# A change to a kernel

A Trainium2 kernel in Tile for eight cores. Each change is traced through the code before it is run; then its result is given, and at the end why.

## The inputs

From the reference program:

~~~python
kernel_name = 'mk_xattn_ffn_d1_seqx_r8_deec02'
~~~

The reference program's inputs, by name, type and shape, before any split over the cores:

~~~text
x: bfloat16 [16, 64, 256]
ctx_512: bfloat16 [16, 64, 64]
L0_xattn_Wq: bfloat16 [2048, 256]
L0_xattn_w_kc_q: bfloat16 [16, 128, 192]
L0_xattn_w_kc_kv: bfloat16 [16, 128, 64]
L0_xattn_W_qr: bfloat16 [16, 192, 64]
L0_xattn_W_kr: bfloat16 [16, 64, 64]
L0_xattn_Wo: bfloat16 [256, 2048]
L0_ffn_router_w: bfloat16 [16, 256]
L0_ffn_expert_bias: bfloat16 [16]
L0_ffn_gate_proj: bfloat16 [16, 256, 224]
L0_ffn_up_proj: bfloat16 [16, 256, 224]
L0_ffn_down_proj: bfloat16 [16, 224, 256]
~~~

## The kernel

This version passes the check below.

~~~python
import ml_dtypes
import numpy as np
from concourse import mybir
BF = mybir.dt.bfloat16
F32 = mybir.dt.float32
ACT = mybir.ActivationFunctionType
ALU = mybir.AluOpType
AX = mybir.AxisListType
CORES = ("core_a", "core_b", "hbm")
E, I, H = 16, 224, 256
NCH = E * I // 128
def input_shard_spec():
    return {
        "x": (CORES, None, None),
        "ctx_512": (CORES, None, None),
        "L0_xattn_Wq": (CORES, None),
        "L0_xattn_w_kc_q": (CORES, None, None),
        "L0_xattn_w_kc_kv": (CORES, None, None),
        "L0_xattn_W_qr": (CORES, None, None),
        "L0_xattn_W_kr": (CORES, None, None),
        "L0_xattn_Wo": (None, CORES),
    }
def _tables():
    inv = 1.0 / 10000.0 ** (np.arange(0, 64, 2, dtype=np.float32) / 64)
    f = np.arange(64, dtype=np.float32)[:, None] * inv[None, :]
    sin = np.repeat(np.sin(f), 2, axis=-1)
    cos = np.repeat(np.cos(f), 2, axis=-1)
    sin_signed = np.concatenate([-sin[:, :32], sin[:, 32:]], axis=1)
    rope = np.concatenate([cos, sin_signed], axis=1).astype(np.float32)
    rope = np.concatenate([rope, rope], axis=0)
    ident = np.eye(128, dtype=np.float32)
    ones = np.kron(np.eye(2), np.ones((64, 64))).astype(np.float32)
    cst = np.concatenate([ident, ones], axis=1).astype(ml_dtypes.bfloat16)
    sel = np.zeros((16, E * I), np.float32)
    for e in range(E):
        sel[e, e * I:(e + 1) * I] = 1.0
    return rope, cst, sel.astype(ml_dtypes.bfloat16)
def kernel(tc, ins, outs):
    nc = tc.nc
    out = outs[0]
    rope_np, cst_np, sel_np = _tables()
    rope_d = nc.inline_tensor(rope_np, name="rope_tab")
    cst_d = nc.inline_tensor(cst_np, name="cst_tab")
    sel_d = nc.inline_tensor(sel_np, name="sel_tab")
    groups = [list(range(8))]
    from contextlib import ExitStack
    with ExitStack() as st:
        sb = st.enter_context(tc.tile_pool(name="sb", bufs=1))
        wq = sb.tile([128, 2, 256], BF, name="wq")
        wkcq = sb.tile([128, 2, 192], BF, name="wkcq")
        wqr = sb.tile([96, 2, 2, 64], BF, name="wqr")
        wkr = sb.tile([64, 2, 64], BF, name="wkr")
        wkv = sb.tile([128, 2, 64], BF, name="wkv")
        wo = sb.tile([128, 2, 256], BF, name="wo")
        x_sb = sb.tile([128, 256], BF, name="x_sb")
        kv = sb.tile([128, 2, 64], BF, name="kv")
        rope = sb.tile([128, 128], F32, name="rope")
        cst = sb.tile([128, 256], BF, name="cst")
        sel = sb.tile([16, E * I], BF, name="sel")
        rw = sb.tile([16, 256], BF, name="rw")
        bias = sb.tile([1, 16], BF, name="bias")
        gate = [sb.tile([128, 2, 4 * I], BF, name=f"gate{g}") for g in range(4)]
        up = [sb.tile([128, 2, 4 * I], BF, name=f"up{g}") for g in range(4)]
        down = [sb.tile([128, 7, 256], BF, name=f"down{g}") for g in range(4)]
        nc.sync.dma_start(wkcq[:], ins["L0_xattn_w_kc_q"].rearrange("h k q -> k h q"))
        nc.scalar.dma_start(wq[:], ins["L0_xattn_Wq"].rearrange("(h k) c -> k h c", h=2))
        nc.sync.dma_start(cst[:], cst_d[:, :])
        nc.scalar.dma_start(x_sb[:], ins["x"].rearrange("b s c -> (b s) c"))
        nc.sync.dma_start(wqr[:], ins["L0_xattn_W_qr"].rearrange("h (j p) r -> p h j r", p=96))
        nc.sync.dma_start(wkr[:], ins["L0_xattn_W_kr"].rearrange("h d r -> d h r"))
        nc.sync.dma_start(wo[:], ins["L0_xattn_Wo"].rearrange("(j p) k -> p j k", p=128))
        nc.sync.dma_start(wkv[:], ins["L0_xattn_w_kc_kv"].rearrange("h k d -> k h d"))
        for hh in range(2):
            nc.sync.dma_start(kv[hh * 64:(hh + 1) * 64, :, :], ins["ctx_512"].rearrange("b l d -> l b d"))
        nc.sync.dma_start(rope[:], rope_d[:, :])
        nc.sync.dma_start(rw[:], ins["L0_ffn_router_w"][:, :])
        nc.sync.dma_start(bias[:], ins["L0_ffn_expert_bias"].rearrange("(o e) -> o e", o=1))
        nc.sync.dma_start(sel[:], sel_d[:, :])
        gp, upj, dn = ins["L0_ffn_gate_proj"], ins["L0_ffn_up_proj"], ins["L0_ffn_down_proj"]
        for g in range(4):
            for t, src in ((gate[g], gp), (up[g], upj)):
                for j in range(2):
                    nc.sync.dma_start(
                        t[:, j, :].rearrange("p (e i) -> p e i", e=4),
                        src[4 * g:4 * g + 4].rearrange("e (p j) i -> p j e i", j=2)[:, j],
                    )
        dflat = dn.rearrange("e i h -> (e i) h")
        for g in range(4):
            nc.sync.dma_start(
                down[g][:], dflat[896 * g:896 * (g + 1), :].rearrange("(c p) h -> p c h", p=128)
            )
        ident, ones_bd = cst[:, 0:128], cst[:, 128:256]
        eps = sb.tile([128, 1], F32, name="eps")
        nc.vector.memset(eps[:], 1e-5)
        ones_row = sb.tile([1, 128], BF, name="ones_row")
        nc.vector.memset(ones_row[:], 1.0)
        bdk = sb.tile([128, 128], BF, name="bdk")
        nc.vector.memset(bdk[:], 0.0)
        bd = [sb.tile([128, 128], BF, name=f"bd{b}") for b in range(2)]
        for b in range(2):
            nc.vector.memset(bd[b][:], 0.0)
        m_mine = sb.tile([128, 2, 128], BF, name="m_mine")
        v_mine = sb.tile([128, 256], BF, name="v_mine")
        m_all = sb.tile([128, 8, 2, 128], BF, name="m_all")
        v_all = sb.tile([128, 8, 256], BF, name="v_all")
        o_mine = sb.tile([128, 256], BF, name="o_mine")
        o_all = sb.tile([128, 8, 256], BF, name="o_all")
        def layernorm(src, name):
            stats = sb.tile([128, 6], F32, name=name + "_st")
            mv = sb.tile([128, 2], F32, name=name + "_mv")
            nc.vector.bn_stats(stats[:], src)
            nc.vector.bn_aggr(mv[:], stats[:])
            rstd = sb.tile([128, 1], F32, name=name + "_rs")
            nc.scalar.activation(rstd[:], mv[:, 1:2], ACT.Ln, bias=eps[:], scale=1.0)
            nc.scalar.activation(rstd[:], rstd[:], ACT.Exp, scale=-0.5)
            xh = sb.tile([128, 256], BF, name=name + "_xh")
            nc.vector.tensor_scalar(xh[:], src, mv[:, 0:1], rstd[:], op0=ALU.subtract, op1=ALU.mult)
            return xh
        with tc.psum_pool(name="pa", bufs=1) as pa:
            pt_sb = sb.tile([96, 2, 2, 256], BF, name="pt_sb")
            for h in range(2):
                pt = pa.tile([96, 2, 256], F32, name=f"pt{h}", tag=f"pt{h}")
                for j in range(2):
                    nc.tensor.matmul(pt[:, j, :], wkcq[:, h, 96 * j:96 * j + 96], wq[:, h, :], start=True, stop=True)
                if h == 0:
                    nc.vector.tensor_copy(pt_sb[:, h], pt[:])
                else:
                    nc.scalar.copy(pt_sb[:, h], pt[:])
            wkrT = pa.tile([128, 64], BF, name="wkrT", tag="a0")
            nc.tensor.transpose(wkrT[:], wkr[:].rearrange("d h r -> d (h r)"), ident[0:64, 0:64])
            nc.vector.tensor_copy(bdk[0:64, 0:64], wkrT[0:64, :])
            nc.vector.tensor_copy(bdk[64:128, 64:128], wkrT[64:128, :])
            rt = pa.tile([128, 256], F32, name="rt", tag="a1")
            for h in range(2):
                for j in range(2):
                    nc.tensor.matmul(rt[64 * h:64 * h + 64, :], wqr[:, h, j, :], pt_sb[:, h, j, :], start=(j == 0), stop=(j == 1))
            rt_sb = sb.tile([128, 256], BF, name="rt_sb")
            nc.vector.tensor_copy(rt_sb[:], rt[:])
            mp = pa.tile([128, 2, 128], F32, name="mp", tag="a2")
            for j in range(2):
                nc.tensor.matmul(mp[:, j, :], rt_sb[:, 128 * j:128 * j + 128], bdk[:], start=True, stop=True)
            nc.vector.tensor_copy(m_mine[:], mp[:])
            woT = pa.tile([128, 2, 256], BF, name="woT", tag="a3")
            for h in range(2):
                for j in range(2):
                    nc.tensor.transpose(woT[:, h, 128 * j:128 * j + 128], wo[:, j, 128 * h:128 * h + 128], ident)
            woT_sb = sb.tile([128, 2, 256], BF, name="woT_sb")
            nc.scalar.copy(woT_sb[:], woT[:])
            vp = pa.tile([128, 256], F32, name="vp", tag="a0")
            for h in range(2):
                nc.tensor.matmul(vp[64 * h:64 * h + 64, :], wkv[:, h, :], woT_sb[:, h, :], start=True, stop=True)
            nc.scalar.copy(v_mine[:], vp[:])
            with tc.collective(replica_groups=groups, shared_outs=[m_all[:], v_all[:]], sems=2) as cc:
                s0, s1 = cc.sems
                n0 = cc.remote_dma_broadcast_einops(
                    m_all[:].rearrange("p r j d -> p r (j d)"), m_mine[:].rearrange("p j d -> p (j d)"),
                    remote_sem=s0, repeat="R p f -> S p R f")
                n1 = cc.remote_dma_broadcast_einops(v_all[:], v_mine[:], remote_sem=s1, repeat="R p f -> S p R f")
                cc.wait_inc(s0, n0, acquire=[m_all[:]])
                cc.wait_inc(s1, n1, acquire=[v_all[:]])
            xh1 = layernorm(x_sb[:], "ln1")
            xTp = pa.tile([128, 2, 128], BF, name="xTp", tag="a1")
            for j in range(2):
                nc.tensor.transpose(xTp[:, j, :], xh1[:, 128 * j:128 * j + 128], ident)
            xT = sb.tile([128, 2, 128], BF, name="xT")
            nc.vector.tensor_copy(xT[:], xTp[:])
            rc = sb.tile([128, 2, 64], F32, name="rc")
            rs = sb.tile([128, 2, 64], F32, name="rs")
            cosb = rope[:, 0:64].unsqueeze(1).broadcast_to([128, 2, 64])
            nc.vector.tensor_tensor(rc[:], kv[:], cosb, op=ALU.mult)
            for half in range(2):
                sinb = rope[:, 64 + 32 * half:96 + 32 * half].unsqueeze(1).broadcast_to([128, 2, 32])
                nc.vector.tensor_tensor(
                    rs[:, :, 32 * half:32 * half + 32], kv[:, :, 32 - 32 * half:64 - 32 * half], sinb, op=ALU.mult
                )
            for b in range(2):
                for hh in range(2):
                    sl = slice(64 * hh, 64 * hh + 64)
                    nc.vector.tensor_tensor(bd[b][sl, sl], rc[sl, b, :], rs[sl, b, :], op=ALU.add)
            bdT = [sb.tile([128, 128], BF, name=f"bdT{b}") for b in range(2)]
            for b in range(2):
                bp = pa.tile([128, 128], BF, name=f"bp{b}", tag="a2")
                nc.tensor.transpose(bp[:], bd[b][:], ident)
                nc.vector.tensor_copy(bdT[b][:], bp[:])
            rwT = sb.tile([128, 2, 16], BF, name="rwT")
            rwp = pa.tile([128, 2, 16], BF, name="rwp", tag="a3")
            for j in range(2):
                nc.tensor.transpose(rwp[:, j, :], rw[:].rearrange("e (p j) -> e j p", j=2)[:, j, :], ident[0:16, 0:16])
            nc.vector.tensor_copy(rwT[:], rwp[:])
            tT = sb.tile([128, 8, 128], BF, name="tT")
            for q in range(2):
                tp = pa.tile([128, 4, 128], F32, name=f"tp{q}", tag=f"pt{q}")
                for k in range(4):
                    for j in range(2):
                        nc.tensor.matmul(tp[:, k, :], m_all[:, 4 * q + k, j, :], xT[:, j, :], start=(j == 0), stop=(j == 1))
                if q == 0:
                    nc.vector.tensor_copy(tT[:, 4 * q:4 * q + 4, :], tp[:])
                else:
                    nc.scalar.copy(tT[:, 4 * q:4 * q + 4, :], tp[:])
            e_sb = sb.tile([128, 16, 64], BF, name="e_sb")
            eT = sb.tile([128, 8, 128], BF, name="eT")
            nmax = sb.tile([128, 16], F32, name="nmax")
            for q in range(2):
                sp = pa.tile([128, 4, 128], F32, name=f"sp{q}", tag=f"sp{q}")
                for k in range(4):
                    for b in range(2):
                        nc.tensor.matmul(
                            sp[64 * b:64 * b + 64, k, :], tT[:, 4 * q + k, 64 * b:64 * b + 64], bdT[b][:], start=True, stop=True
                        )
                nc.vector.tensor_reduce(
                    nmax[:, 8 * q:8 * q + 8], sp[:].rearrange("p k (h l) -> p (k h) l", h=2), axis=AX.X, op=ALU.max, negate=True
                )
                for hd in range(8):
                    nc.scalar.activation(
                        e_sb[:, 8 * q + hd, :], sp[:].rearrange("p k (h l) -> p (k h) l", h=2)[:, hd, :], ACT.Exp,
                        bias=nmax[:, 8 * q + hd:8 * q + hd + 1], scale=1.0,
                    )
                ep = pa.tile([128, 4, 128], BF, name=f"ep{q}", tag=f"a{q}")
                for k in range(4):
                    nc.tensor.transpose(
                        ep[:, k, :], e_sb[:, 8 * q + 2 * k:8 * q + 2 * k + 2, :].rearrange("p h l -> p (h l)"), ident
                    )
                nc.vector.tensor_copy(eT[:, 4 * q:4 * q + 4, :], ep[:])
            cT = sb.tile([128, 8, 128], BF, name="cT")
            for b in range(2):
                rhs = eT[:, :, 64 * b:64 * b + 64]
                smp = pa.tile([128, 8, 64], F32, name=f"smp{b}", tag=f"sp{b}")
                nc.tensor.matmul(smp[:], ones_bd, rhs, start=True, stop=True)
                rinv = sb.tile([128, 8, 64], F32, name=f"rinv{b}")
                nc.vector.reciprocal(rinv[:], smp[:])
                cp = pa.tile([128, 8, 64], F32, name=f"cp{b}", tag=f"pt{b}")
                nc.tensor.matmul(cp[:], bd[b][:], rhs, start=True, stop=True)
                nc.vector.tensor_tensor(cT[:, :, 64 * b:64 * b + 64], cp[:], rinv[:], op=ALU.mult)
            yp = pa.tile([128, 256], F32, name="yp", tag="a2")
            for k in range(8):
                nc.tensor.matmul(yp[:], cT[:, k, :], v_all[:, k, :], start=(k == 0), stop=(k == 7))
            x1 = sb.tile([128, 256], F32, name="x1")
            nc.vector.tensor_tensor(x1[:], yp[:], x_sb[:], op=ALU.add)
            xh2 = layernorm(x1[:], "ln2")
            x2p = pa.tile([128, 2, 128], BF, name="x2p", tag="a3")
            for j in range(2):
                nc.tensor.transpose(x2p[:, j, :], xh2[:].rearrange("t (p j) -> t j p", j=2)[:, j, :], ident)
            x2T = sb.tile([128, 2, 128], BF, name="x2T")
            nc.vector.tensor_copy(x2T[:], x2p[:])
            lp = pa.tile([128, 16], F32, name="lp", tag="a0")
            for j in range(2):
                nc.tensor.matmul(lp[:], x2T[:, j, :], rwT[:, j, :], start=(j == 0), stop=False)
            nc.tensor.matmul(lp[:], ones_row[:], bias[:], start=False, stop=True)
            lg = sb.tile([128, 16], F32, name="lg")
            nc.vector.tensor_copy(lg[:], lp[:])
            top = sb.tile([128, 8], F32, name="top")
            nc.vector.max(top[:], lg[:])
            nm = sb.tile([128, 1], F32, name="nm")
            nc.vector.tensor_scalar_mul(nm[:], top[:, 0:1], -1.0)
            ex = sb.tile([128, 16], F32, name="ex")
            nc.scalar.activation(ex[:], lg[:], ACT.Exp, bias=nm[:], scale=1.0)
            exm = sb.tile([128, 16], F32, name="exm")
            sm = sb.tile([128, 1], F32, name="sm")
            nc.vector.scalar_tensor_tensor(exm[:], lg[:], top[:, 3:4], ex[:], op0=ALU.is_ge, op1=ALU.mult, accum_out=sm[:])
            rsm = sb.tile([128, 1], F32, name="rsm")
            nc.vector.reciprocal(rsm[:], sm[:])
            wt = sb.tile([128, 16], BF, name="wt")
            nc.vector.tensor_scalar_mul(wt[:], exm[:], rsm[:])
            wtp = pa.tile([16, 128], BF, name="wtp", tag="a1")
            nc.tensor.transpose(wtp[:], wt[:], ident)
            wT = sb.tile([16, 128], BF, name="wT")
            nc.vector.tensor_copy(wT[:], wtp[:])
        with tc.psum_pool(name="pf", bufs=1) as pf, tc.tile_pool(name="fs", bufs=2) as fs:
            op = pf.tile([128, 256], F32, name="op")
            for k in range(7):
                gps = pf.tile([128, 4, 128], F32, name="gps", bufs=2)
                ups = pf.tile([128, 4, 128], F32, name="ups", bufs=2)
                wps = pf.tile([128, 4, 128], F32, name="wps", bufs=2)
                for w4, ps in ((gate, gps), (up, ups)):
                    for c in range(4):
                        ch = 4 * k + c
                        g, o = divmod(ch, 7)
                        for j in range(2):
                            nc.tensor.matmul(ps[:, c, :], w4[g][:, j, 128 * o:128 * o + 128], x2T[:, j, :], start=(j == 0), stop=(j == 1))
                for c in range(4):
                    ch = 4 * k + c
                    nc.tensor.matmul(wps[:, c, :], sel[:, 128 * ch:128 * ch + 128], wT[:], start=True, stop=True)
                sg = fs.tile([128, 4, 128], BF, name="sg")
                nc.scalar.activation(sg[:], gps[:], ACT.Silu)
                su = fs.tile([128, 4, 128], BF, name="su")
                nc.vector.tensor_tensor(su[:], ups[:], sg[:], op=ALU.mult)
                wb = fs.tile([128, 4, 128], BF, name="wb")
                nc.scalar.copy(wb[:], wps[:])
                aw = fs.tile([128, 4, 128], BF, name="aw")
                nc.vector.tensor_tensor(aw[:], su[:], wb[:], op=ALU.mult)
                for c in range(4):
                    ch = 4 * k + c
                    g, o = divmod(ch, 7)
                    nc.tensor.matmul(op[:], aw[:, c, :], down[g][:, o, :], start=(ch == 0), stop=(ch == NCH - 1))
            nc.vector.tensor_tensor(o_mine[:], op[:], x1[:], op=ALU.add)
        with tc.collective(replica_groups=groups, shared_outs=[o_all[:]], sems=1) as cc:
            (s2,) = cc.sems
            n2 = cc.remote_dma_broadcast_einops(o_all[:], o_mine[:], remote_sem=s2, repeat="R p f -> S p R f")
            cc.wait_inc(s2, n2, acquire=[o_all[:]])
        nc.sync.dma_start(out.rearrange("(r b) s c -> (b s) r c", r=8), o_all[:])
~~~

## The check

Each version is built for the chip and then run in the instruction-level simulator with its race detector on. The run must end, and the outputs must be finite and agree with the reference within bounds. A version can fail by a data race, a semaphore race, a deadlock, NaN or inf, wrong values, a read of memory that it has not written, or a refusal by the build. The simulator fills memory that was never written with NaN and refuses most reads of bytes that still belong to an earlier tile. Tile gives a tile its slot at its first write; tiles of one tag take their slots in the order in which the code first writes them, while other ready work may be reordered; a deadlock over slots is found when the kernel is built. The race detector takes semaphore waits and drains, with what follows from them, as order. Queue order serves between TensorE's matmuls and transposes, except in the row-tile case below; on another engine it does not order a compute instruction's write after an earlier compute instruction's read, whatever the distance. It also counts as data races, when nothing orders them, two engines on one PSUM bank and 32-partition quadrant, reads included; two matmuls from different row tiles of one tiling mode into one bank and quadrant; and two Pool instructions in which different Q7 cores both read or both write the same 16 partitions, the cores being counted from each operand's start partition. A wait on an engine's compute instruction covers its earlier compute instructions. Most reads of SBUF or PSUM bytes last written under another tensor's name are refused, padding included.

## Change 1, to the kernel above

~~~diff
--- before.py
+++ after.py
@@ -6,9 +6,9 @@
 ACT = mybir.ActivationFunctionType
 ALU = mybir.AluOpType
 AX = mybir.AxisListType
+ENG = mybir.EngineType
 CORES = ("core_a", "core_b", "hbm")
 E, I, H = 16, 224, 256
-NCH = E * I // 128
 def input_shard_spec():
     return {
         "x": (CORES, None, None),
@@ -28,24 +28,30 @@
     sin_signed = np.concatenate([-sin[:, :32], sin[:, 32:]], axis=1)
     rope = np.concatenate([cos, sin_signed], axis=1).astype(np.float32)
     rope = np.concatenate([rope, rope], axis=0)
-    ident = np.eye(128, dtype=np.float32)
-    ones = np.kron(np.eye(2), np.ones((64, 64))).astype(np.float32)
-    cst = np.concatenate([ident, ones], axis=1).astype(ml_dtypes.bfloat16)
-    sel = np.zeros((16, E * I), np.float32)
+    ident = np.eye(128, dtype=np.float32).astype(ml_dtypes.bfloat16)
+    sel = np.zeros((16, 4, 128), np.float32)
     for e in range(E):
-        sel[e, e * I:(e + 1) * I] = 1.0
-    return rope, cst, sel.astype(ml_dtypes.bfloat16)
+        sel[e, e // 4, 32 * (e % 4):32 * (e % 4) + 32] = 1.0
+    return rope, ident, sel.astype(ml_dtypes.bfloat16)
 def kernel(tc, ins, outs):
     nc = tc.nc
     out = outs[0]
-    rope_np, cst_np, sel_np = _tables()
+    rope_np, ident_np, sel_np = _tables()
     rope_d = nc.inline_tensor(rope_np, name="rope_tab")
-    cst_d = nc.inline_tensor(cst_np, name="cst_tab")
+    ident_d = nc.inline_tensor(ident_np, name="ident_tab")
     sel_d = nc.inline_tensor(sel_np, name="sel_tab")
     groups = [list(range(8))]
+    def after(later, earlier, reason):
+        tc.add_manual_dep(
+            later.ins, earlier.ins.name,
+            mybir.DependencyInfo(mybir.DependencyClass.Sync, mybir.DependencyReason.DATA), reason=reason,
+        )
     from contextlib import ExitStack
     with ExitStack() as st:
         sb = st.enter_context(tc.tile_pool(name="sb", bufs=1))
+        pp = st.enter_context(tc.psum_pool(name="pp", bufs=1))
+        def ps(shape, dt, bank, name):
+            return pp.tile(shape, dt, name=name, tag=f"bank{bank}")
         wq = sb.tile([128, 2, 256], BF, name="wq")
         wkcq = sb.tile([128, 2, 192], BF, name="wkcq")
         wqr = sb.tile([96, 2, 2, 64], BF, name="wqr")
@@ -55,57 +61,54 @@
         x_sb = sb.tile([128, 256], BF, name="x_sb")
         kv = sb.tile([128, 2, 64], BF, name="kv")
         rope = sb.tile([128, 128], F32, name="rope")
-        cst = sb.tile([128, 256], BF, name="cst")
-        sel = sb.tile([16, E * I], BF, name="sel")
+        ident_t = sb.tile([128, 128], BF, name="ident_t")
+        sel = sb.tile([16, 4, 128], BF, name="sel")
         rw = sb.tile([16, 256], BF, name="rw")
         bias = sb.tile([1, 16], BF, name="bias")
         gate = [sb.tile([128, 2, 4 * I], BF, name=f"gate{g}") for g in range(4)]
         up = [sb.tile([128, 2, 4 * I], BF, name=f"up{g}") for g in range(4)]
         down = [sb.tile([128, 7, 256], BF, name=f"down{g}") for g in range(4)]
-        nc.sync.dma_start(wkcq[:], ins["L0_xattn_w_kc_q"].rearrange("h k q -> k h q"))
-        nc.scalar.dma_start(wq[:], ins["L0_xattn_Wq"].rearrange("(h k) c -> k h c", h=2))
-        nc.sync.dma_start(cst[:], cst_d[:, :])
-        nc.scalar.dma_start(x_sb[:], ins["x"].rearrange("b s c -> (b s) c"))
-        nc.sync.dma_start(wqr[:], ins["L0_xattn_W_qr"].rearrange("h (j p) r -> p h j r", p=96))
-        nc.sync.dma_start(wkr[:], ins["L0_xattn_W_kr"].rearrange("h d r -> d h r"))
-        nc.sync.dma_start(wo[:], ins["L0_xattn_Wo"].rearrange("(j p) k -> p j k", p=128))
-        nc.sync.dma_start(wkv[:], ins["L0_xattn_w_kc_kv"].rearrange("h k d -> k h d"))
-        for hh in range(2):
-            nc.sync.dma_start(kv[hh * 64:(hh + 1) * 64, :, :], ins["ctx_512"].rearrange("b l d -> l b d"))
-        nc.sync.dma_start(rope[:], rope_d[:, :])
-        nc.sync.dma_start(rw[:], ins["L0_ffn_router_w"][:, :])
-        nc.sync.dma_start(bias[:], ins["L0_ffn_expert_bias"].rearrange("(o e) -> o e", o=1))
-        nc.sync.dma_start(sel[:], sel_d[:, :])
-        gp, upj, dn = ins["L0_ffn_gate_proj"], ins["L0_ffn_up_proj"], ins["L0_ffn_down_proj"]
-        for g in range(4):
-            for t, src in ((gate[g], gp), (up[g], upj)):
-                for j in range(2):
-                    nc.sync.dma_start(
-                        t[:, j, :].rearrange("p (e i) -> p e i", e=4),
-                        src[4 * g:4 * g + 4].rearrange("e (p j) i -> p j e i", j=2)[:, j],
-                    )
-        dflat = dn.rearrange("e i h -> (e i) h")
-        for g in range(4):
-            nc.sync.dma_start(
-                down[g][:], dflat[896 * g:896 * (g + 1), :].rearrange("(c p) h -> p c h", p=128)
-            )
-        ident, ones_bd = cst[:, 0:128], cst[:, 128:256]
-        eps = sb.tile([128, 1], F32, name="eps")
-        nc.vector.memset(eps[:], 1e-5)
-        ones_row = sb.tile([1, 128], BF, name="ones_row")
-        nc.vector.memset(ones_row[:], 1.0)
-        bdk = sb.tile([128, 128], BF, name="bdk")
-        nc.vector.memset(bdk[:], 0.0)
-        bd = [sb.tile([128, 128], BF, name=f"bd{b}") for b in range(2)]
-        for b in range(2):
-            nc.vector.memset(bd[b][:], 0.0)
+        ident = ident_t[:]
         m_mine = sb.tile([128, 2, 128], BF, name="m_mine")
         v_mine = sb.tile([128, 256], BF, name="v_mine")
         m_all = sb.tile([128, 8, 2, 128], BF, name="m_all")
         v_all = sb.tile([128, 8, 256], BF, name="v_all")
         o_mine = sb.tile([128, 256], BF, name="o_mine")
         o_all = sb.tile([128, 8, 256], BF, name="o_all")
-        def layernorm(src, name):
+        eps = sb.tile([128, 1], F32, name="eps")
+        ones_row = sb.tile([1, 128], BF, name="ones_row")
+        bd = [sb.tile([128, 128], BF, name=f"bd{b}") for b in range(2)]
+        junk = sb.tile([128, 512], BF, name="junk")
+        st.enter_context(tc.manual_schedule(engines={ENG.PE, ENG.Activation, ENG.DVE, ENG.SP}))
+        nc.sync.dma_start(wkcq[:], ins["L0_xattn_w_kc_q"].rearrange("h k q -> k h q"))
+        nc.scalar.dma_start(wq[:], ins["L0_xattn_Wq"].rearrange("(h k) c -> k h c", h=2))
+        for h in range(2):
+            nc.sync.dma_start(wqr[:, :, h, :], ins["L0_xattn_W_qr"][h].rearrange("(j p) r -> p j r", p=96))
+        nc.scalar.dma_start(ident_t[:], ident_d[:, :])
+        nc.sync.dma_start(wkr[:], ins["L0_xattn_W_kr"].rearrange("h d r -> d h r"))
+        nc.scalar.preload_act_table_set("natural_log_exp_and_others")
+        nc.sync.dma_start(wo[:], ins["L0_xattn_Wo"].rearrange("(j p) k -> p j k", p=128))
+        nc.sync.dma_start(wkv[:], ins["L0_xattn_w_kc_kv"].rearrange("h k d -> k h d"))
+        nc.sync.dma_start(x_sb[:], ins["x"].rearrange("b s c -> (b s) c"))
+        for hh in range(2):
+            nc.sync.dma_start(kv[hh * 64:(hh + 1) * 64, :, :], ins["ctx_512"].rearrange("b l d -> l b d"))
+        nc.sync.dma_start(rope[:], rope_d[:, :])
+        nc.sync.dma_start(rw[:], ins["L0_ffn_router_w"][:, :])
+        gp, upj, dn = ins["L0_ffn_gate_proj"], ins["L0_ffn_up_proj"], ins["L0_ffn_down_proj"]
+        def bulk(t, src, g):
+            return [nc.sync.dma_start(
+                t[g][:, :, e * I:(e + 1) * I], src[4 * g + e].rearrange("(p j) i -> p j i", j=2)) for e in range(4)]
+        nc.vector.memset(junk[:], 0.0)
+        nc.vector.memset(eps[:], 1e-5)
+        nc.vector.memset(ones_row[:], 1.0)
+        for b in range(2):
+            nc.gpsimd.memset(bd[b][:], 0.0)
+        def warm(n, name):
+            jp = ps([128, 512], F32, 7, name)
+            for _ in range(n):
+                nc.tensor.matmul(jp[:], junk[:, 0:128], junk[:], start=True, stop=True)
+        warm(6, "warm0")
+        def ln_stats(src, name):
             stats = sb.tile([128, 6], F32, name=name + "_st")
             mv = sb.tile([128, 2], F32, name=name + "_mv")
             nc.vector.bn_stats(stats[:], src)
@@ -113,186 +116,235 @@
             rstd = sb.tile([128, 1], F32, name=name + "_rs")
             nc.scalar.activation(rstd[:], mv[:, 1:2], ACT.Ln, bias=eps[:], scale=1.0)
             nc.scalar.activation(rstd[:], rstd[:], ACT.Exp, scale=-0.5)
+            return mv, rstd
+        def ln_apply(src, mv, rstd, name):
             xh = sb.tile([128, 256], BF, name=name + "_xh")
             nc.vector.tensor_scalar(xh[:], src, mv[:, 0:1], rstd[:], op0=ALU.subtract, op1=ALU.mult)
             return xh
-        with tc.psum_pool(name="pa", bufs=1) as pa:
-            pt_sb = sb.tile([96, 2, 2, 256], BF, name="pt_sb")
-            for h in range(2):
-                pt = pa.tile([96, 2, 256], F32, name=f"pt{h}", tag=f"pt{h}")
+        pt_sb = sb.tile([96, 2, 2, 256], BF, name="pt_sb")
+        pts = []
+        for h in range(2):
+            pt = ps([96, 2, 256], F32, 1 + h, f"pt{h}")
+            for j in range(2):
+                nc.tensor.matmul(pt[:, j, :], wkcq[:, h, 96 * j:96 * j + 96], wq[:, h, :], start=True, stop=True)
+            pts.append(pt)
+        wT_p = ps([128, 3, 128], BF, 0, "wT_p")
+        for j in range(2):
+            nc.tensor.transpose(wT_p[:, j, 0:96], wqr[:, j].rearrange("p h r -> p (h r)"), ident[0:96, 0:96])
+        nc.tensor.transpose(wT_p[:, 2, 0:64], wkr[:].rearrange("d h r -> d (h r)"), ident[0:64, 0:64])
+        wT_sb = sb.tile([128, 3, 128], BF, name="wT_sb")
+        nc.vector.tensor_copy(wT_sb[:, 0:2, 0:96], wT_p[:, 0:2, 0:96])
+        nc.vector.tensor_copy(wT_sb[:, 2, 0:64], wT_p[:, 2, 0:64])
+        nc.scalar.copy(pt_sb[:, 0], pts[0][:])
+        ap_ = ps([96, 4, 64], F32, 3, "ap_")
+        for h in range(2):
+            for j in range(2):
+                sl = slice(64 * h, 64 * h + 64)
+                nc.tensor.matmul(ap_[:, 2 * h + j, :], wT_sb[sl, j, 0:96], wT_sb[sl, 2, 0:64], start=True, stop=True)
+        nc.scalar.copy(pt_sb[:, 1], pts[1][:])
+        a_sb = sb.tile([96, 4, 64], BF, name="a_sb")
+        nc.vector.tensor_copy(a_sb[:], ap_[:])
+        woT = ps([128, 2, 256], BF, 5, "woT")
+        for h in range(2):
+            for j in range(2):
+                nc.tensor.transpose(woT[:, h, 128 * j:128 * j + 128], wo[:, j, 128 * h:128 * h + 128], ident)
+        mp = ps([128, 2, 128], F32, 4, "mp")
+        for h in range(2):
+            for jc in range(2):
+                for jq in range(2):
+                    nc.tensor.matmul(
+                        mp[:, jc, 64 * h:64 * h + 64], pt_sb[:, h, jq, 128 * jc:128 * jc + 128], a_sb[:, 2 * h + jq, :],
+                        start=(jq == 0), stop=(jq == 1))
+        m_ready = nc.vector.tensor_copy(m_mine[:], mp[:])
+        woT_sb = sb.tile([128, 2, 256], BF, name="woT_sb")
+        nc.scalar.copy(woT_sb[:], woT[:])
+        vp = ps([128, 256], F32, 6, "vp")
+        for h in range(2):
+            nc.tensor.matmul(vp[64 * h:64 * h + 64, :], wkv[:, h, :], woT_sb[:, h, :], start=True, stop=True)
+        nc.scalar.copy(v_mine[:], vp[:])
+        with tc.collective(replica_groups=groups, shared_outs=[m_all[:], v_all[:]], sems=2) as cc:
+            s0, s1 = cc.sems
+            n0 = cc.remote_dma_broadcast_einops(
+                m_all[:].rearrange("p r j d -> p r (j d)"), m_mine[:].rearrange("p j d -> p (j d)"),
+                remote_sem=s0, repeat="R p f -> S p R f")
+            n1 = cc.remote_dma_broadcast_einops(v_all[:], v_mine[:], remote_sem=s1, repeat="R p f -> S p R f")
+            cc.wait_inc(s0, n0, acquire=[m_all[:]])
+            cc.wait_inc(s1, n1, acquire=[v_all[:]])
+        for g in range(4):
+            loads = bulk(gate, gp, g) + bulk(up, upj, g)
+            if g == 0:
+                loads.append(nc.sync.dma_start(bias[:], ins["L0_ffn_expert_bias"].rearrange("(o e) -> o e", o=1)))
+                loads.append(nc.sync.dma_start(sel[:], sel_d[:, :, :]))
+            loads.append(nc.sync.dma_start(
+                down[g][:], dn[4 * g:4 * g + 4].rearrange("e (ii b) h -> (e ii) b h", b=7)))
+            for ld in loads:
+                after(ld, m_ready, "exchange first")
+        mv1, rstd1 = ln_stats(x_sb[:], "ln1")
+        xh1 = ln_apply(x_sb[:], mv1, rstd1, "ln1")
+        xTp = ps([128, 2, 128], BF, 0, "xTp")
+        for j in range(2):
+            nc.tensor.transpose(xTp[:, j, :], xh1[:, 128 * j:128 * j + 128], ident)
+        xT = sb.tile([128, 2, 128], BF, name="xT")
+        nc.scalar.copy(xT[:], xTp[:])
+        rc = sb.tile([128, 2, 64], F32, name="rc")
+        rs = sb.tile([128, 2, 64], F32, name="rs")
+        cosb = rope[:, 0:64].unsqueeze(1).broadcast_to([128, 2, 64])
+        nc.vector.tensor_tensor(rc[:], kv[:], cosb, op=ALU.mult)
+        for half in range(2):
+            sinb = rope[:, 64 + 32 * half:96 + 32 * half].unsqueeze(1).broadcast_to([128, 2, 32])
+            nc.vector.tensor_tensor(
+                rs[:, :, 32 * half:32 * half + 32], kv[:, :, 32 - 32 * half:64 - 32 * half], sinb, op=ALU.mult
+            )
+        for b in range(2):
+            for hh in range(2):
+                sl = slice(64 * hh, 64 * hh + 64)
+                nc.vector.tensor_tensor(bd[b][sl, sl], rc[sl, b, :], rs[sl, b, :], op=ALU.add)
+        bdT = sb.tile([128, 2, 128], BF, name="bdT")
+        bp = ps([128, 2, 128], BF, 3, "bp")
+        for b in range(2):
+            nc.tensor.transpose(bp[:, b, :], bd[b][:], ident)
+        nc.scalar.copy(bdT[:], bp[:])
+        rwT = sb.tile([128, 2, 16], BF, name="rwT")
+        rwp = ps([128, 2, 16], BF, 5, "rwp")
+        for j in range(2):
+            nc.tensor.transpose(rwp[:, j, :], rw[:].rearrange("e (p j) -> e j p", j=2)[:, j, :], ident[0:16, 0:16])
+        nc.vector.tensor_copy(rwT[:], rwp[:])
+        warm(6, "warm1")
+        tT = sb.tile([128, 8, 128], BF, name="tT")
+        for q in range(2):
+            tp = ps([128, 4, 128], F32, 1 + q, f"tp{q}")
+            for k in range(4):
                 for j in range(2):
-                    nc.tensor.matmul(pt[:, j, :], wkcq[:, h, 96 * j:96 * j + 96], wq[:, h, :], start=True, stop=True)
-                if h == 0:
-                    nc.vector.tensor_copy(pt_sb[:, h], pt[:])
-                else:
-                    nc.scalar.copy(pt_sb[:, h], pt[:])
-            wkrT = pa.tile([128, 64], BF, name="wkrT", tag="a0")
-            nc.tensor.transpose(wkrT[:], wkr[:].rearrange("d h r -> d (h r)"), ident[0:64, 0:64])
-            nc.vector.tensor_copy(bdk[0:64, 0:64], wkrT[0:64, :])
-            nc.vector.tensor_copy(bdk[64:128, 64:128], wkrT[64:128, :])
-            rt = pa.tile([128, 256], F32, name="rt", tag="a1")
-            for h in range(2):
-                for j in range(2):
-                    nc.tensor.matmul(rt[64 * h:64 * h + 64, :], wqr[:, h, j, :], pt_sb[:, h, j, :], start=(j == 0), stop=(j == 1))
-            rt_sb = sb.tile([128, 256], BF, name="rt_sb")
-            nc.vector.tensor_copy(rt_sb[:], rt[:])
-            mp = pa.tile([128, 2, 128], F32, name="mp", tag="a2")
-            for j in range(2):
-                nc.tensor.matmul(mp[:, j, :], rt_sb[:, 128 * j:128 * j + 128], bdk[:], start=True, stop=True)
-            nc.vector.tensor_copy(m_mine[:], mp[:])
-            woT = pa.tile([128, 2, 256], BF, name="woT", tag="a3")
-            for h in range(2):
-                for j in range(2):
-                    nc.tensor.transpose(woT[:, h, 128 * j:128 * j + 128], wo[:, j, 128 * h:128 * h + 128], ident)
-            woT_sb = sb.tile([128, 2, 256], BF, name="woT_sb")
-            nc.scalar.copy(woT_sb[:], woT[:])
-            vp = pa.tile([128, 256], F32, name="vp", tag="a0")
-            for h in range(2):
-                nc.tensor.matmul(vp[64 * h:64 * h + 64, :], wkv[:, h, :], woT_sb[:, h, :], start=True, stop=True)
-            nc.scalar.copy(v_mine[:], vp[:])
-            with tc.collective(replica_groups=groups, shared_outs=[m_all[:], v_all[:]], sems=2) as cc:
-                s0, s1 = cc.sems
-                n0 = cc.remote_dma_broadcast_einops(
-                    m_all[:].rearrange("p r j d -> p r (j d)"), m_mine[:].rearrange("p j d -> p (j d)"),
-                    remote_sem=s0, repeat="R p f -> S p R f")
-                n1 = cc.remote_dma_broadcast_einops(v_all[:], v_mine[:], remote_sem=s1, repeat="R p f -> S p R f")
-                cc.wait_inc(s0, n0, acquire=[m_all[:]])
-                cc.wait_inc(s1, n1, acquire=[v_all[:]])
-            xh1 = layernorm(x_sb[:], "ln1")
-            xTp = pa.tile([128, 2, 128], BF, name="xTp", tag="a1")
-            for j in range(2):
-                nc.tensor.transpose(xTp[:, j, :], xh1[:, 128 * j:128 * j + 128], ident)
-            xT = sb.tile([128, 2, 128], BF, name="xT")
-            nc.vector.tensor_copy(xT[:], xTp[:])
-            rc = sb.tile([128, 2, 64], F32, name="rc")
-            rs = sb.tile([128, 2, 64], F32, name="rs")
-            cosb = rope[:, 0:64].unsqueeze(1).broadcast_to([128, 2, 64])
-            nc.vector.tensor_tensor(rc[:], kv[:], cosb, op=ALU.mult)
-            for half in range(2):
-                sinb = rope[:, 64 + 32 * half:96 + 32 * half].unsqueeze(1).broadcast_to([128, 2, 32])
-                nc.vector.tensor_tensor(
-                    rs[:, :, 32 * half:32 * half + 32], kv[:, :, 32 - 32 * half:64 - 32 * half], sinb, op=ALU.mult
-                )
+                    nc.tensor.matmul(tp[:, k, :], m_all[:, 4 * q + k, j, :], xT[:, j, :], start=(j == 0), stop=(j == 1))
+            if q == 0:
+                nc.vector.tensor_copy(tT[:, 0:4, :], tp[:])
+            else:
+                nc.scalar.copy(tT[:, 4:8, :], tp[:])
+        e_sb = sb.tile([128, 16, 64], BF, name="e_sb")
+        en = sb.tile([128, 16, 64], BF, name="en")
+        eT = sb.tile([128, 8, 128], BF, name="eT")
+        nmax = sb.tile([128, 16], F32, name="nmax")
+        sums = sb.tile([128, 16], F32, name="sums")
+        rinv = sb.tile([128, 16], F32, name="rinv")
+        sub = sb.tile([128, 8, 64], F32, name="sub")
+        sps = []
+        for q in range(2):
+            sp = ps([128, 4, 128], F32, 4 + q, f"sp{q}")
+            for k in range(4):
+                for b in range(2):
+                    nc.tensor.matmul(
+                        sp[64 * b:64 * b + 64, k, :], tT[:, 4 * q + k, 64 * b:64 * b + 64], bdT[:, b, :], start=True, stop=True
+                    )
+            sps.append(sp[:].rearrange("p k (h l) -> p (k h) l", h=2))
+        nc.vector.tensor_reduce(nmax[:, 0:8], sps[0], axis=AX.X, op=ALU.max, negate=True)
+        nc.vector.tensor_reduce(nmax[:, 8:16], sps[1], axis=AX.X, op=ALU.max, negate=True)
+        for hd in range(8):
+            nc.scalar.activation(
+                e_sb[:, hd, :], sps[0][:, hd, :], ACT.Exp, bias=nmax[:, hd:hd + 1], scale=1.0, accum_out=sums[:, hd:hd + 1])
+        nc.vector.tensor_tensor(sub[:], sps[1], nmax[:, 8:16].unsqueeze(2).broadcast_to([128, 8, 64]), op=ALU.add)
+        nc.scalar.activation(e_sb[:, 8:16, :], sub[:], ACT.Exp)
+        def norm(q):
+            nc.vector.reciprocal(rinv[:, 8 * q:8 * q + 8], sums[:, 8 * q:8 * q + 8])
+            nc.vector.tensor_tensor(
+                en[:, 8 * q:8 * q + 8, :], e_sb[:, 8 * q:8 * q + 8, :],
+                rinv[:, 8 * q:8 * q + 8].unsqueeze(2).broadcast_to([128, 8, 64]), op=ALU.mult)
+        def tr(q):
+            ep = ps([128, 4, 128], BF, 3 * q, f"ep{q}")
+            for k in range(4):
+                nc.tensor.transpose(
+                    ep[:, k, :], en[:, 8 * q + 2 * k:8 * q + 2 * k + 2, :].rearrange("p h l -> p (h l)"), ident)
+            nc.scalar.copy(eT[:, 4 * q:4 * q + 4, :], ep[:])
+        norm(0)
+        tr(0)
+        nc.vector.tensor_reduce(sums[:, 8:16], e_sb[:, 8:16, :], axis=AX.X, op=ALU.add)
+        norm(1)
+        tr(1)
+        cT = sb.tile([128, 8, 128], BF, name="cT")
+        yp = ps([128, 256], F32, 6, "yp")
+        for q in range(2):
+            cp = ps([128, 4, 2, 64], F32, 1 + q, f"cp{q}")
             for b in range(2):
-                for hh in range(2):
-                    sl = slice(64 * hh, 64 * hh + 64)
-                    nc.vector.tensor_tensor(bd[b][sl, sl], rc[sl, b, :], rs[sl, b, :], op=ALU.add)
-            bdT = [sb.tile([128, 128], BF, name=f"bdT{b}") for b in range(2)]
-            for b in range(2):
-                bp = pa.tile([128, 128], BF, name=f"bp{b}", tag="a2")
-                nc.tensor.transpose(bp[:], bd[b][:], ident)
-                nc.vector.tensor_copy(bdT[b][:], bp[:])
-            rwT = sb.tile([128, 2, 16], BF, name="rwT")
-            rwp = pa.tile([128, 2, 16], BF, name="rwp", tag="a3")
-            for j in range(2):
-                nc.tensor.transpose(rwp[:, j, :], rw[:].rearrange("e (p j) -> e j p", j=2)[:, j, :], ident[0:16, 0:16])
-            nc.vector.tensor_copy(rwT[:], rwp[:])
-            tT = sb.tile([128, 8, 128], BF, name="tT")
-            for q in range(2):
-                tp = pa.tile([128, 4, 128], F32, name=f"tp{q}", tag=f"pt{q}")
-                for k in range(4):
+                nc.tensor.matmul(cp[:, :, b, :], bd[b][:], eT[:, 4 * q:4 * q + 4, 64 * b:64 * b + 64], start=True, stop=True)
+            dst = cT[:, 4 * q:4 * q + 4, :].rearrange("p k (b s) -> p k b s", b=2)
+            if q == 0:
+                nc.vector.tensor_copy(dst, cp[:])
+            else:
+                nc.scalar.copy(dst, cp[:])
+        for k in range(8):
+            nc.tensor.matmul(yp[:], cT[:, k, :], v_all[:, k, :], start=(k == 0), stop=(k == 7))
+        x1 = sb.tile([128, 256], F32, name="x1")
+        nc.vector.tensor_tensor(x1[:], yp[:], x_sb[:], op=ALU.add)
+        mv2, rstd2 = ln_stats(x1[:], "ln2")
+        xh2 = ln_apply(x1[:], mv2, rstd2, "ln2")
+        x2p = ps([128, 2, 128], BF, 0, "x2p")
+        for j in range(2):
+            nc.tensor.transpose(x2p[:, j, :], xh2[:].rearrange("t (p j) -> t j p", j=2)[:, j, :], ident)
+        x2T = sb.tile([128, 2, 128], BF, name="x2T")
+        nc.vector.tensor_copy(x2T[:], x2p[:])
+        lp = ps([128, 16], F32, 3, "lp")
+        for j in range(2):
+            nc.tensor.matmul(lp[:], x2T[:, j, :], rwT[:, j, :], start=(j == 0), stop=False)
+        nc.tensor.matmul(lp[:], ones_row[:], bias[:], start=False, stop=True)
+        top = sb.tile([128, 8], F32, name="top")
+        nc.vector.max(top[:], lp[:])
+        nm = sb.tile([128, 1], F32, name="nm")
+        nc.vector.tensor_scalar_mul(nm[:], top[:, 0:1], -1.0)
+        ex = sb.tile([128, 16], F32, name="ex")
+        nc.scalar.activation(ex[:], lp[:], ACT.Exp, bias=nm[:], scale=1.0)
+        nc.scalar.preload_act_table_set("silu_and_others")
+        exm = sb.tile([128, 16], F32, name="exm")
+        sm = sb.tile([128, 1], F32, name="sm")
+        nc.vector.scalar_tensor_tensor(exm[:], lp[:], top[:, 3:4], ex[:], op0=ALU.is_ge, op1=ALU.mult, accum_out=sm[:])
+        rsm = sb.tile([128, 1], F32, name="rsm")
+        nc.vector.reciprocal(rsm[:], sm[:])
+        wt = sb.tile([128, 16], BF, name="wt")
+        nc.vector.tensor_scalar_mul(wt[:], exm[:], rsm[:])
+        wT = sb.tile([16, 128], BF, name="wT")
+        wB = sb.tile([128, 4, 128], BF, name="wB")
+        units = [(g, bs) for g in range(4) for bs in (range(0, 4), range(4, 7))]
+        banks = [(1, 2), (4, 7), (0, 5)]
+        op = ps([128, 256], F32, 6, "op")
+        gu, aws = {}, {}
+        def gate_up(u):
+            g, bs = units[u]
+            pair = [ps([128, 4, 128], F32, banks[u % 3][s], f"gu{u}_{s}") for s in range(2)]
+            for s, w in enumerate((gate, up)):
+                wv = w[g][:].rearrange("p j (q b) -> p j q b", b=7)
+                for n, b in enumerate(bs):
                     for j in range(2):
-                        nc.tensor.matmul(tp[:, k, :], m_all[:, 4 * q + k, j, :], xT[:, j, :], start=(j == 0), stop=(j == 1))
-                if q == 0:
-                    nc.vector.tensor_copy(tT[:, 4 * q:4 * q + 4, :], tp[:])
-                else:
-                    nc.scalar.copy(tT[:, 4 * q:4 * q + 4, :], tp[:])
-            e_sb = sb.tile([128, 16, 64], BF, name="e_sb")
-            eT = sb.tile([128, 8, 128], BF, name="eT")
-            nmax = sb.tile([128, 16], F32, name="nmax")
-            for q in range(2):
-                sp = pa.tile([128, 4, 128], F32, name=f"sp{q}", tag=f"sp{q}")
-                for k in range(4):
-                    for b in range(2):
-                        nc.tensor.matmul(
-                            sp[64 * b:64 * b + 64, k, :], tT[:, 4 * q + k, 64 * b:64 * b + 64], bdT[b][:], start=True, stop=True
-                        )
-                nc.vector.tensor_reduce(
-                    nmax[:, 8 * q:8 * q + 8], sp[:].rearrange("p k (h l) -> p (k h) l", h=2), axis=AX.X, op=ALU.max, negate=True
-                )
-                for hd in range(8):
-                    nc.scalar.activation(
-                        e_sb[:, 8 * q + hd, :], sp[:].rearrange("p k (h l) -> p (k h) l", h=2)[:, hd, :], ACT.Exp,
-                        bias=nmax[:, 8 * q + hd:8 * q + hd + 1], scale=1.0,
-                    )
-                ep = pa.tile([128, 4, 128], BF, name=f"ep{q}", tag=f"a{q}")
-                for k in range(4):
-                    nc.tensor.transpose(
-                        ep[:, k, :], e_sb[:, 8 * q + 2 * k:8 * q + 2 * k + 2, :].rearrange("p h l -> p (h l)"), ident
-                    )
-                nc.vector.tensor_copy(eT[:, 4 * q:4 * q + 4, :], ep[:])
-            cT = sb.tile([128, 8, 128], BF, name="cT")
-            for b in range(2):
-                rhs = eT[:, :, 64 * b:64 * b + 64]
-                smp = pa.tile([128, 8, 64], F32, name=f"smp{b}", tag=f"sp{b}")
-                nc.tensor.matmul(smp[:], ones_bd, rhs, start=True, stop=True)
-                rinv = sb.tile([128, 8, 64], F32, name=f"rinv{b}")
-                nc.vector.reciprocal(rinv[:], smp[:])
-                cp = pa.tile([128, 8, 64], F32, name=f"cp{b}", tag=f"pt{b}")
-                nc.tensor.matmul(cp[:], bd[b][:], rhs, start=True, stop=True)
-                nc.vector.tensor_tensor(cT[:, :, 64 * b:64 * b + 64], cp[:], rinv[:], op=ALU.mult)
-            yp = pa.tile([128, 256], F32, name="yp", tag="a2")
-            for k in range(8):
-                nc.tensor.matmul(yp[:], cT[:, k, :], v_all[:, k, :], start=(k == 0), stop=(k == 7))
-            x1 = sb.tile([128, 256], F32, name="x1")
-            nc.vector.tensor_tensor(x1[:], yp[:], x_sb[:], op=ALU.add)
-            xh2 = layernorm(x1[:], "ln2")
-            x2p = pa.tile([128, 2, 128], BF, name="x2p", tag="a3")
-            for j in range(2):
-                nc.tensor.transpose(x2p[:, j, :], xh2[:].rearrange("t (p j) -> t j p", j=2)[:, j, :], ident)
-            x2T = sb.tile([128, 2, 128], BF, name="x2T")
-            nc.vector.tensor_copy(x2T[:], x2p[:])
-            lp = pa.tile([128, 16], F32, name="lp", tag="a0")
-            for j in range(2):
-                nc.tensor.matmul(lp[:], x2T[:, j, :], rwT[:, j, :], start=(j == 0), stop=False)
-            nc.tensor.matmul(lp[:], ones_row[:], bias[:], start=False, stop=True)
-            lg = sb.tile([128, 16], F32, name="lg")
-            nc.vector.tensor_copy(lg[:], lp[:])
-            top = sb.tile([128, 8], F32, name="top")
-            nc.vector.max(top[:], lg[:])
-            nm = sb.tile([128, 1], F32, name="nm")
-            nc.vector.tensor_scalar_mul(nm[:], top[:, 0:1], -1.0)
-            ex = sb.tile([128, 16], F32, name="ex")
-            nc.scalar.activation(ex[:], lg[:], ACT.Exp, bias=nm[:], scale=1.0)
-            exm = sb.tile([128, 16], F32, name="exm")
-            sm = sb.tile([128, 1], F32, name="sm")
-            nc.vector.scalar_tensor_tensor(exm[:], lg[:], top[:, 3:4], ex[:], op0=ALU.is_ge, op1=ALU.mult, accum_out=sm[:])
-            rsm = sb.tile([128, 1], F32, name="rsm")
-            nc.vector.reciprocal(rsm[:], sm[:])
-            wt = sb.tile([128, 16], BF, name="wt")
-            nc.vector.tensor_scalar_mul(wt[:], exm[:], rsm[:])
-            wtp = pa.tile([16, 128], BF, name="wtp", tag="a1")
-            nc.tensor.transpose(wtp[:], wt[:], ident)
-            wT = sb.tile([16, 128], BF, name="wT")
-            nc.vector.tensor_copy(wT[:], wtp[:])
-        with tc.psum_pool(name="pf", bufs=1) as pf, tc.tile_pool(name="fs", bufs=2) as fs:
-            op = pf.tile([128, 256], F32, name="op")
-            for k in range(7):
-                gps = pf.tile([128, 4, 128], F32, name="gps", bufs=2)
-                ups = pf.tile([128, 4, 128], F32, name="ups", bufs=2)
-                wps = pf.tile([128, 4, 128], F32, name="wps", bufs=2)
-                for w4, ps in ((gate, gps), (up, ups)):
-                    for c in range(4):
-                        ch = 4 * k + c
-                        g, o = divmod(ch, 7)
-                        for j in range(2):
-                            nc.tensor.matmul(ps[:, c, :], w4[g][:, j, 128 * o:128 * o + 128], x2T[:, j, :], start=(j == 0), stop=(j == 1))
-                for c in range(4):
-                    ch = 4 * k + c
-                    nc.tensor.matmul(wps[:, c, :], sel[:, 128 * ch:128 * ch + 128], wT[:], start=True, stop=True)
-                sg = fs.tile([128, 4, 128], BF, name="sg")
-                nc.scalar.activation(sg[:], gps[:], ACT.Silu)
-                su = fs.tile([128, 4, 128], BF, name="su")
-                nc.vector.tensor_tensor(su[:], ups[:], sg[:], op=ALU.mult)
-                wb = fs.tile([128, 4, 128], BF, name="wb")
-                nc.scalar.copy(wb[:], wps[:])
-                aw = fs.tile([128, 4, 128], BF, name="aw")
-                nc.vector.tensor_tensor(aw[:], su[:], wb[:], op=ALU.mult)
-                for c in range(4):
-                    ch = 4 * k + c
-                    g, o = divmod(ch, 7)
-                    nc.tensor.matmul(op[:], aw[:, c, :], down[g][:, o, :], start=(ch == 0), stop=(ch == NCH - 1))
-            nc.vector.tensor_tensor(o_mine[:], op[:], x1[:], op=ALU.add)
+                        nc.tensor.matmul(pair[s][:, n, :], wv[:, j, :, b], x2T[:, j, :], start=(j == 0), stop=(j == 1))
+            gu[u] = pair
+        def act(u):
+            g, bs = units[u]
+            n = len(bs)
+            gps, ups = gu[u]
+            sg = sb.tile([128, 4, 128], BF, name=f"sg{u}")
+            nc.scalar.activation(sg[:, 0:n], gps[:, 0:n], ACT.Silu)
+            su = sb.tile([128, 4, 128], BF, name=f"su{u}")
+            nc.vector.tensor_tensor(su[:, 0:n], ups[:, 0:n], sg[:, 0:n], op=ALU.mult)
+            aw = sb.tile([128, 4, 128], BF, name=f"aw{u}")
+            nc.vector.tensor_tensor(
+                aw[:, 0:n], su[:, 0:n], wB[:, g, :].unsqueeze(1).broadcast_to([128, n, 128]), op=ALU.mult)
+            aws[u] = aw
+        def down_mm(u):
+            g, bs = units[u]
+            for n, b in enumerate(bs):
+                nc.tensor.matmul(op[:], aws[u][:, n, :], down[g][:, b, :], start=(u == 0 and n == 0), stop=(u == 7 and n == 2))
+        gate_up(0)
+        wtp = ps([16, 128], BF, 3, "wtp")
+        nc.tensor.transpose(wtp[:], wt[:], ident)
+        nc.vector.tensor_copy(wT[:], wtp[:])
+        gate_up(1)
+        wps = ps([128, 4, 128], F32, 3, "wps")
+        for g in range(4):
+            nc.tensor.matmul(wps[:, g, :], sel[:, g, :], wT[:], start=True, stop=True)
+        nc.vector.tensor_copy(wB[:], wps[:])
+        for u in range(8):
+            act(u)
+            if u + 2 < 8:
+                gate_up(u + 2)
+            down_mm(u)
+        nc.vector.tensor_tensor(o_mine[:], op[:], x1[:], op=ALU.add)
         with tc.collective(replica_groups=groups, shared_outs=[o_all[:]], sems=1) as cc:
             (s2,) = cc.sems
             n2 = cc.remote_dma_broadcast_einops(o_all[:], o_mine[:], remote_sem=s2, repeat="R p f -> S p R f")
~~~

### Trace

1. The diff, hunk by hunk.
   - Tables: `cst` becomes a 128x128 bf16 identity, and `sel` shrinks to [16, 4, 128]. `NCH` goes and `ENG` arrives.
   - An `after` helper and one PSUM pool `pp` are added, with tags `bank0` to `bank7`, `bufs=1`.
   - Loads are reordered under `manual_schedule`. `wqr` is now indexed [p, j, h, r], and the FFN loads wait on `m_ready`.
   - Junk matmuls write `bank7`, and `bd` is cleared on Pool.
   - The fold is rebuilt: `wT_p` (bank 0), `ap_` (bank 3), `mp` (bank 4), `woT` (5), `vp` (6).
   - Attention: softmax is normalised before the transposes, with `accum_out=sums`, `sub`, `en` and `cp`.
   - Router reads `lp` straight from PSUM, and the Silu table set is preloaded.
   - FFN: eight units rotate over the bank pairs (1,2), (4,7), (0,5), with `op` in bank 6 and `wB` as weights.

2. Tables and loads. `sel[e, e // 4, 32*(e%4) : +32]` makes `wB[q, g, t]` the weight of expert 4g + q//32. The gate operand is `w[g][:].rearrange("p j (q b) -> p j q b", b=7)`: 896 = 128*7 columns, so q = 32*e + ii because 224 = 32*7. `down[g]` comes from `"e (ii b) h -> (e ii) b h"`, giving partition 32*e + ii and block b. The three layouts agree. `sel`'s DMA source and target are both [16, 4, 128].

3. `wqr` was [p, h, j, r] and is now written through `wqr[:, :, h, :]` from `"(j p) r -> p j r"`, p=96. Both h are written, so `wqr[:, j].rearrange("p h r -> p (h r)")` reads written bytes, [96, 128]. Its transpose is [128, 96] in `wT_p[:, j, 0:96]`, with identity [96, 96]. `wkr` as [64, 128] transposes to `wT_p[:, 2, 0:64]`. The copies take exactly 0:96 of the first two slots and 0:64 of the third, so the unwritten padding is not read.

4. Space. Eight tags with one bank each fill the eight PSUM banks. The largest tile, [128, 4, 128] fp32, is 2048 bytes, one bank. In SBUF, `sel` shrinks and the FFN intermediates total 8*3*1024 = 24 KiB per partition. gate and up are 4*3584 each (28 KiB together), and down is 14 KiB. The total stays far below 208 KiB.

5. Do the banks rotate without a cycle under the manual order?
   - Bank 3: `ap_`, `bp`, `ep1`, `lp`, `wtp`, `wps`. Each is read out before the next is written in program order; `lp`'s last reader, the `scalar_tensor_tensor`, precedes the `wtp` transpose.
   - Bank 0: `wT_p`, `xTp`, `ep0`, `x2p`, then units 2 and 5.
   - Bank 6: `vp`, `yp`, `op`. `op` is first written in `down_mm(0)`, after `x1` has read `yp`.
   - Units: `gate_up(2)` takes (0,5) after `act(0)`. `gate_up(3)` takes (1,2) after `act(1)`, and unit 0 was read in `act(0)`. `gate_up(7)`, the last, takes (4,7) after `act(5)`; unit 4 used that pair and was read in `act(4)`.
   No wait points forward here.

6. The fold's matmuls, by row position. The lines:
   `sl = slice(64 * h, 64 * h + 64)`
   `nc.tensor.matmul(ap_[:, 2 * h + j, :], wT_sb[sl, j, 0:96], wT_sb[sl, 2, 0:64], start=True, stop=True)`.
   Trips:
   - h=0, j=0 and j=1: operands at partitions 0 to 63, K=64, M=96, so the row tile starts at 0. Outputs are columns 0-63 and 64-127 of bank 3, partitions 0-95.
   - h=1, j=0 and j=1: operands at partitions 64 to 127, so the row tile starts at 64. Outputs are columns 128-191 and 192-255 of the same bank 3, partitions 0-95.
   K and M are equal throughout, so this is one tiling mode, with two row tiles writing bank 3 in quadrants 0, 1 and 2.

7. Does anything order h=0's writes before h=1's? Both read `wT_sb`, whose two copies are on VectorE. The first matmul already needs slots 0 and 2, hence both copies; the third needs nothing later. `nc.scalar.copy(pt_sb[:, 0], pts[0][:])` precedes the loop on ScalarE and the second `pt_sb` copy follows it, but neither is an operand of these matmuls. No `after` call names them. Within TensorE only queue order remains, and the check does not accept that across row tiles. The Trainium skill's PSUM page says that different row tiles may not access one bank at the same time and that software must synchronise them, reporting the collision error for such writes. The disjoint columns do not help, because the conflict is by bank and quadrant. The suspicion stands, as a data race on `ap_`.

8. Was this shape present before? The old fold used `rt[64*h : ...]` with K=96 operands from partition 0 and `bdk` with K=128. Those were column tiles or the whole array. The block-diagonal `bdk` kept the two heads in one K=128 matmul; the new code replaces it with K=64 halves, which is where the second row tile appears.

9. Other small-K instructions. The `wkr` transpose has K=64 at row 0 and the `wqr` transposes K=96 at row 0, all at one row start. `lp`'s bias matmul has K=1 at row 0, beside K=128 ones, a different tiling mode. `wps` and the `rwp` transposes have K=16 at row 0. `vp` and `sp` split by output partitions with K=128, which are column tiles. Only `ap_` mixes row starts.

10. Remaining attention places. `mp` accumulates jq=0,1 consecutively per (jc, h) column block, so a later `start` clears only finished groups' bits. `accum_out` fills `sums[:, 0:8]` before `norm(0)`; the reduce fills 8:16 before `norm(1)`. `sub` is `sps[1]` plus negated maxima, with one PSUM input, then Exp. `bd` is zeroed on Pool with SBUF memsets over all 128 partitions before VectorE adds the diagonal blocks, a tracked dependency. `rs[:, :, ...]` is written whole.

11. Router and FFN values. `top`, `ex` and `exm` each read `lp` in PSUM as a single PSUM tensor input, chained through `nm` and `ex`, so ScalarE and VectorE alternate on bank 3. For units with three blocks, `0:n` slices limit every read to written columns. `op` starts at u=0, n=0 and stops at u=7, n=2, with no other start in bank 6 between. The arithmetic closes.

12. Weighing. Layout, slots and values hold up. The fault is in the `ap_` loop: two row tiles, one bank, three shared quadrants, back to back with no wait between. It is in the program text on every schedule and comes early, before the first collective. The expected first failure is a data race.

Verdict before the run: it fails with a data race (chance of passing: 4 in 100).

### Result

The version failed with a data race.

~~~text
concourse.bass_interp.WorkerRaceCondition: Worker process crashed during simulation: 1 (exit code 1), 2 (exit code 1), 3 (exit code 1), 4 (exit code 1), 5 (exit code 1), 6 (exit code 1), 7 (exit code 1), 8 (exit code 1)
Worker 1 raised bass_rust.PsumBankConflict: PSUM bank conflict (core 0): PE WRITE(ap__179) and the earlier PE WRITE(ap__179) both use PSUM bank 4, partitions 0-31, and nothing orders them: the earlier instruction is PE instruction #30 and engine PE is only synchronized with PE instructions through #26. PSUM collision: two Tensor Engine matmuls from different row tiles (stationary operands at SBUF partitions 0 and 64, tiling mode 64x128) write the same PSUM bank quadrant (partitions 0-95 and 0-95) without ordering. The PE array runs different row tiles of one tiling mode concurrently; on trn2 t [cut]
Prior Instruction I-181 :  PE Matmult out=[dt.float32@ap__179_set+64:[[256, 96], [1, 64]]] in=[dt.bfloat16@wT_sb_175_set+256:[[384, 64], [1, 64]], dt.bfloat16@wT_sb_175_set+128:[[384, 64], [1, 96]]] start_tensor_calc=True stop_tensor_calc=True tile_size=(64, 128) tile_position=(0, 0) ldweights=False  layer=timed_kernel
Current Instruction I-182 :  PE Matmult out=[dt.float32@ap__179_set+128:[[256, 96], [1, 64]]] in=[dt.bfloat16@wT_sb_175_set+24832:[[384, 64], [1, 64]], dt.bfloat16@wT_sb_175_set+24576:[[384, 64], [1, 96]]] start_tensor_calc=True stop_tensor_calc=True tile_size=(64, 128) tile_position=(64, 0) ldweights=False  layer=timed_kernel
Prior Instruction Traceback:
File "kernel.py", line 143, in kernel
nc.tensor.matmul(ap_[:, 2 * h + j, :], wT_sb[sl, j, 0:96], wT_sb[sl, 2, 0:64], start=True, stop=True)
~~~

## Trying a fix

Steps 6 to 8 found it. The earlier write I-181 is h=0, j=1 at row tile (0, 0); I-182 is h=1, j=0 at (64, 0). Both are 64x128 and write `ap_` on partitions 0-95, in physical bank 4, under tag `bank3`.

~~~diff
--- before.py
+++ after.py
@@ -137,12 +137,13 @@
         nc.vector.tensor_copy(wT_sb[:, 2, 0:64], wT_p[:, 2, 0:64])
         nc.scalar.copy(pt_sb[:, 0], pts[0][:])
-        ap_ = ps([96, 4, 64], F32, 3, "ap_")
+        aps = [ps([96, 2, 64], F32, 3 + 3 * h, f"ap{h}") for h in range(2)]
         for h in range(2):
             for j in range(2):
                 sl = slice(64 * h, 64 * h + 64)
-                nc.tensor.matmul(ap_[:, 2 * h + j, :], wT_sb[sl, j, 0:96], wT_sb[sl, 2, 0:64], start=True, stop=True)
+                nc.tensor.matmul(aps[h][:, j, :], wT_sb[sl, j, 0:96], wT_sb[sl, 2, 0:64], start=True, stop=True)
         nc.scalar.copy(pt_sb[:, 1], pts[1][:])
         a_sb = sb.tile([96, 4, 64], BF, name="a_sb")
-        nc.vector.tensor_copy(a_sb[:], ap_[:])
+        for h in range(2):
+            nc.vector.tensor_copy(a_sb[:, 2 * h:2 * h + 2, :], aps[h][:])
         woT = ps([128, 2, 256], BF, 5, "woT")
         for h in range(2):
~~~

Row tile 0 now writes only the `bank3` tile and row tile 64 only the `bank6` tile, so the pair shares no bank. `bank6` is first reused by `vp`, whose write follows the second `a_sb` copy in program order; no slot cycle arises. There are still eight tags, and the two copies fill all four `a_sb` slots. No other printed bank mixes row starts of one tiling mode. The remaining risk is a fault later in the large change that this early race hid. Chance of passing: 83 in 100.

The patched version passed the check.

The run confirms that separate banks for the two row tiles end the report and that nothing later was hidden; the patched version was not run on a chip. The patch cures the fault without ordering the two heads' matmuls. It gives up one wider copy for two, and `vp` now waits in `bank6` for the second one. No other place needs mending.

## Why change 1 failed

What decides the case is that two row tiles of one tiling mode may not write one PSUM bank and quadrant without a wait or an explicit drain between them; queue order and disjoint columns do not count. The check states it, and so does the Trainium skill's PSUM page. Before the change, full-height and row-0 operands kept the fold on one row start. On a chip the fault is harmful: that page reports error 1004 at four or more fp32 columns per matmul, and each here writes 64.

The trace in hindsight. The verdict before the run was right. Steps 6 and 7 decided it, and step 9's recount holds: the other matmuls and transposes with fewer than 128 rows start at row 0.

Step 6's "bank 3" is the tag, while the message counts the allocator's banks. The passing run of the patched version bears out the bank rotation, the table layouts and the softmax in the simulator, since the patch leaves those lines alone apart from one more early tile in `bank6`.

To carry over. When a change brings in matmuls of one tiling mode whose operands start at different partitions, as when a block-diagonal matmul is split into halves at 0 and 64, check that no two row tiles write the same PSUM bank and 32-partition quadrant unless a wait or an explicit drain orders them; disjoint columns are not enough.
